# A change to a kernel

A Trainium2 kernel in raw Bass for eight cores. Each change is traced through the code before it is run; then its result is given, and at the end why.

## The inputs

From the reference program:

~~~python
kernel_name = 'mk_adaln_d1_jaxref_2048_c56ccb'
def setup_inputs(seed: int = 0):
    np.random.seed(seed)
    _w = jnp.asarray
    def _L0_attn_setup():
        import jax, jax.numpy as jnp
        import numpy as np
        HIDDEN = 2048
        N_HEADS = 16
        N_KV = 8
        HEAD_DIM = HIDDEN // N_HEADS
        GROUPS = N_HEADS // N_KV
        N_LAYERS = 28
        key = jax.random.key(seed)
        k0, k1, k2, k3, k4 = jax.random.split(key, 5)
        std = HIDDEN ** (-0.5)
        o_std = (2 * N_LAYERS) ** (-0.5)
        hidden_states = jax.random.normal(k0, (1, 2048, HIDDEN), dtype=jnp.float32)
        wq = jax.random.normal(k1, (N_HEADS * HEAD_DIM, HIDDEN), dtype=jnp.float32) * std
        wk = jax.random.normal(k2, (N_KV * HEAD_DIM, HIDDEN), dtype=jnp.float32) * std
        wv = jax.random.normal(k3, (N_KV * HEAD_DIM, HIDDEN), dtype=jnp.float32) * std
        wo = jax.random.normal(k4, (HIDDEN, HIDDEN), dtype=jnp.float32) * o_std
        return {'hidden_states': hidden_states, 'wq': wq, 'wk': wk, 'wv': wv, 'wo': wo}
    _L0_attn_in = _L0_attn_setup()
    def _L0_ffn_setup():
        import jax, jax.numpy as jnp
        import numpy as np
        TOP_K = 2
        EPS = 1e-06
        key = jax.random.key(seed)
        ks = jax.random.split(key, 5)
        B, S, D, E = (4, 2048, 2048, 8)
        sd = 1.0 / np.sqrt(D)
        return {'x': jax.random.normal(ks[0], (B, S, D), jnp.float32), 'router_w': jax.random.normal(ks[1], (D, E), jnp.float32) * sd, 'router_b': jnp.zeros((E,), jnp.float32), 'expert_w': jax.random.normal(ks[2], (E, D, D), jnp.float32) * sd, 'expert_b': jnp.zeros((E, D), jnp.float32), 'proj_w': jax.random.normal(ks[3], (D, D), jnp.float32) * sd, 'proj_b': jnp.zeros((D,), jnp.float32), 'norm_w': jnp.ones((D,), jnp.float32)}
    _L0_ffn_in = _L0_ffn_setup()
    _L0_c = _w((lambda *s: np.random.randn(*s).astype(np.float32) * 0.05)(2, 2048))
    _L0_wmod = _w((lambda *s: np.random.randn(*s).astype(np.float32) * 0.05)(2048, 6 * 2048) * (2048 ** -0.5))
    _d = {
        "L0_attn_hidden_states": _L0_attn_in["hidden_states"],
        "L0_attn_wq": _L0_attn_in["wq"],
        "L0_attn_wk": _L0_attn_in["wk"],
        "L0_attn_wv": _L0_attn_in["wv"],
        "L0_attn_wo": _L0_attn_in["wo"],
        "L0_ffn_router_w": _L0_ffn_in["router_w"],
        "L0_ffn_router_b": _L0_ffn_in["router_b"],
        "L0_ffn_expert_w": _L0_ffn_in["expert_w"],
        "L0_ffn_expert_b": _L0_ffn_in["expert_b"],
        "L0_ffn_proj_w": _L0_ffn_in["proj_w"],
        "L0_ffn_proj_b": _L0_ffn_in["proj_b"],
        "L0_ffn_norm_w": _L0_ffn_in["norm_w"],
        "L0_c": _L0_c,
        "L0_wmod": _L0_wmod,
    }
    _x0 = _d["L0_attn_hidden_states"]
    _d["L0_attn_hidden_states"] = jax.random.normal(jax.random.fold_in(jax.random.key(seed), 1), (2, 4096, 2048), dtype=_x0.dtype)
    del _x0
    return _d
~~~

## The kernel

This version passes the check below. Parts that the changes do not touch are left out, as marked.

~~~python
import numpy as np
from contextlib import ExitStack
import concourse.bass as bass
import concourse.mybir as mybir
from concourse.bass_utils import run_bass_kernel_spmd
F32 = mybir.dt.float32
BF16 = mybir.dt.bfloat16
U8 = mybir.dt.uint8
I32 = mybir.dt.int32
U32 = mybir.dt.uint32
AF = mybir.ActivationFunctionType
ALU = mybir.AluOpType
AX = mybir.AxisListType.X
D = 2048
DC = 16
S = 4096
T = 1024
NG = 8
E = 8
KB = 1024
NEG_BIG = -1e30
NTC = S // 128
NB = S // 512
VW = 132
NIT = 32
STEPS = 16
MODS = (2, 3, 4, 5)
CSUM_IT = (9, 13, 17, 25)
NOV = 15
NBK = E + NOV
EC = 256
NCH = D // EC
RING = 11
NSTG = 6
NEO = 4
def _place(nc, backing, name, shape, dtype, off):
    per_part = int(np.prod(shape[1:])) * mybir.dt.size(dtype)
    limit = int(np.prod(backing.shape[1:])) * mybir.dt.size(backing.dtype)
    assert off + per_part <= limit, (name, off, per_part, limit)
    base = nc.lookup_mloc(backing).addr
    return nc.alloc_sbuf_tensor_at(name, list(shape), dtype, offset=base + off)
def build_program():
    nc = bass.Bass("TRN2", target_bir_lowering=False)
    xb = nc.dram_tensor("xb", [S, D], F32, kind="ExternalInput")
    wq_h = nc.dram_tensor("wq_h", [16, 128, DC, 128], F32, kind="ExternalInput")
    wk_t = nc.dram_tensor("wk_t", [D, 1024], F32, kind="ExternalInput")
    wv_t = nc.dram_tensor("wv_t", [D, 1024], F32, kind="ExternalInput")
    wo_h = nc.dram_tensor("wo_h", [128, DC, D], F32, kind="ExternalInput")
    router_w = nc.dram_tensor("router_w", [D, E], F32, kind="ExternalInput")
    router_b = nc.dram_tensor("router_b", [1, E], F32, kind="ExternalInput")
    expert_w = nc.dram_tensor("expert_w", [NCH, E, 128, DC, EC], F32, kind="ExternalInput")
    expert_b = nc.dram_tensor("expert_b", [E, D], F32, kind="ExternalInput")
    proj_w = nc.dram_tensor("proj_w", [128, DC, D], F32, kind="ExternalInput")
    proj_b = nc.dram_tensor("proj_b", [1, D], F32, kind="ExternalInput")
    norm_w = nc.dram_tensor("norm_w", [1, D], F32, kind="ExternalInput")
    cvec = nc.dram_tensor("cvec", [1, D], F32, kind="ExternalInput")
    wmod = nc.dram_tensor("wmod", [D, 6 * D], F32, kind="ExternalInput")
    yout = nc.dram_tensor("yout", [T, D], F32, kind="ExternalOutput")
    ks = nc.dram_tensor("ks", [NG, 128, S], BF16, kind="Internal")
    vs = nc.dram_tensor("vs", [NG, 128, NTC, VW], BF16, kind="Internal")
    x2s = nc.dram_tensor("x2s", [T, D], F32, kind="Internal")
    rows = nc.dram_tensor("rows", [2, D], F32, kind="Internal")
    xs = nc.dram_tensor("xs", [E * T, D], BF16, kind="Internal")
    h2s = nc.dram_tensor("h2s", [8, 128, DC * 128], BF16, kind="Internal")
    eo = nc.dram_tensor("eo", [NBK * 128, D], BF16, kind="Internal")
    arena = nc.alloc_sbuf_tensor("arena", [128, 201 * KB], U8)
    def at(name, shape, dtype, off):
        return _place(nc, arena, name, shape, dtype, off)
# ... lines 69 to 74 left out
    vst = at("vst", [128, 2, 4, 4, VW], BF16, 168 * KB)
# ... lines 76 to 89 left out
    before = at("before", [128, 128], BF16, 81 * KB)
# ... lines 91 to 103 left out
    xt = at("xt", [128, NBK, DC, 128], BF16, 0)
    ebc = at("ebc", [16, D], BF16, 92 * KB)
    ebf = at("ebf", [16, D], F32, 96 * KB)
    eos = at("eos", [128, NEO, EC], BF16, 96 * KB)
    wr = at("wr", [128, RING * DC * EC], BF16, 104 * KB)
    stg = at("stg", [128, NSTG, D], BF16, 168 * KB)
    ebh = at("ebh", [16, D], BF16, 193 * KB)
    ebl = at("ebl", [16, D], BF16, 0)
    slf = at("slf", [1, 2, NCH, NOV], F32, 8 * KB)
    big = at("big", [128, 2, 16, E], F32, 199 * KB)
    sli = at("sli", [1, NCH, NOV], I32, 200 * KB)
    oneh = at("oneh", [16, NBK, 128], BF16, 193 * KB)
    pws = [at("pw0", [128, 8, D], BF16, 0), at("pw1", [128, 4, D], BF16, 176 * KB),
           at("pw2", [128, 4, D], BF16, 104 * KB)]
    gb = at("gb", [128, 2, 2, D], BF16, 32 * KB)
    ct = at("ct", [128, 2, D], BF16, 48 * KB)
    cfr = at("cfr", [128, 2, DC, 128], BF16, 56 * KB)
    x2r = at("x2r", [128, 2, D], F32, 64 * KB)
    cpr = at("cpr", [128, D], F32, 80 * KB)
    h2r = at("h2r", [128, 2, DC, 128], BF16, 120 * KB)
    yt = at("yt", [128, 3, D], F32, 128 * KB)
    pb_b = at("pb_b", [128, D], F32, 152 * KB)
    s3_b = at("s3_b", [128, D], F32, 160 * KB)
    junk = at("junk", [128, 5, 512], BF16, 168 * KB)
    ident = nc.alloc_sbuf_tensor("ident", [128, 128], BF16)
    identf = nc.alloc_sbuf_tensor("identf", [128, 128], F32)
    ones_row = nc.alloc_sbuf_tensor("ones_row", [1, 128], F32)
    ones_col_bf = nc.alloc_sbuf_tensor("ones_col_bf", [128, 1], BF16)
    ones_col = nc.alloc_sbuf_tensor("ones_col", [128, 1], F32)
    ones8 = nc.alloc_sbuf_tensor("ones8", [8, 128], F32)
    dg8 = nc.alloc_sbuf_tensor("dg8", [8, 8], F32)
    km8 = nc.alloc_sbuf_tensor("km8", [8, 1], F32)
    kmx = nc.alloc_sbuf_tensor("kmx", [128, NG], F32)
    kmb = nc.alloc_sbuf_tensor("kmb", [128, NG], F32)
    qmx = nc.alloc_sbuf_tensor("qmx", [128, 8], F32)
    qg1 = nc.alloc_sbuf_tensor("qg1", [128, 1], F32)
    bt = nc.alloc_sbuf_tensor("bt", [128, 4], F32)
    sff = nc.alloc_sbuf_tensor("sff", [128, DC], F32)
    modfm = nc.alloc_sbuf_tensor("modfm", [128, 6, DC], F32)
    gsc = nc.alloc_sbuf_tensor("gsc", [128, DC], F32)
    gsc2 = nc.alloc_sbuf_tensor("gsc2", [128, DC], F32)
    bno = nc.alloc_sbuf_tensor("bno", [128, 2, 24], F32)
    bna = nc.alloc_sbuf_tensor("bna", [128, 2, 2], F32)
    st1 = nc.alloc_sbuf_tensor("st1", [128, 2, 2], F32)
    sc = nc.alloc_sbuf_tensor("sc", [1, 16], F32)
    nwfm = nc.alloc_sbuf_tensor("nwfm", [128, DC], F32)
    rcp = nc.alloc_sbuf_tensor("rcp", [128, 8], F32)
    rb_b = nc.alloc_sbuf_tensor("rb_b", [128, 8, E], F32)
    ridx = nc.alloc_sbuf_tensor("ridx", [128, 8, E], F32)
    sfm = nc.alloc_sbuf_tensor("sfm", [128, DC], BF16)
    cfm = nc.alloc_sbuf_tensor("cfm", [128, DC], F32)
    rwb = nc.alloc_sbuf_tensor("rwb", [128, DC, E], BF16)
    logits = nc.alloc_sbuf_tensor("logits", [128, 2, E], F32)
    lsc = nc.alloc_sbuf_tensor("lsc", [128, E], F32)
    lmx = nc.alloc_sbuf_tensor("lmx", [128, 1], F32)
    msc = nc.alloc_sbuf_tensor("msc", [128, 6, 8], F32)
    oh = nc.alloc_sbuf_tensor("oh", [128, 8, 2, E], F32)
    mkb = nc.alloc_sbuf_tensor("mkb", [128, 8, E], BF16)
    cumb = nc.alloc_sbuf_tensor("cumb", [128, 8, E], BF16)
    ecol = nc.alloc_sbuf_tensor("ecol", [128, E], F32)
    pcol = nc.alloc_sbuf_tensor("pcol", [128, 1], F32)
    pm = nc.alloc_sbuf_tensor("pm", [16, 4], F32)
    posx = nc.alloc_sbuf_tensor("posx", [128, 3, E], F32)
    posf = nc.alloc_sbuf_tensor("posf", [128, 8, 2], F32)
    posi = nc.alloc_sbuf_tensor("posi", [128, 8, 2], U32)
    cnt = nc.alloc_sbuf_tensor("cnt", [128, 4, E], F32)
    jv = nc.alloc_sbuf_tensor("jv", [128, 4, NOV], F32)
    gidx = nc.alloc_sbuf_tensor("gidx", [128, NOV], U32)
    pv = nc.alloc_sbuf_tensor("pv", [128, 4, 16], F32)
    eri = nc.alloc_sbuf_tensor("eri", [128, 16], U32)
    s3fm = nc.alloc_sbuf_tensor("s3fm", [128, DC], F32)
    ssq = nc.alloc_sbuf_tensor("ssq", [128, 8, 4], F32)
    rrms = nc.alloc_sbuf_tensor("rrms", [128, 8, 3], F32)
    bias_g = nc.alloc_sbuf_tensor("bias_g", [128, 2], F32)
    consts = nc.alloc_sbuf_tensor("consts", [128, 8], F32)
    P = [nc.alloc_psum_tensor(f"p{i}", [128, 512], F32) for i in range(4)]
    PS = nc.alloc_psum_tensor("ps4", [128, 4, 512], F32)
    def wo_at(jc, i):
        return wos[jc // 8][:, jc % 8, i * 512:(i + 1) * 512]
    def pw_at(dc, i):
        p, c = (0, dc) if dc < 8 else (dc // 4 - 1, dc % 4)
        return pws[p][:, c, i * 512:(i + 1) * 512]
    def u_tile(tc):
        return u_rings[tc % 4 // 2][:, tc % 2, :]
    def w_slot(n, e):
        return (n * E + e) % RING
    def last_bank(t, i):
        return PS[:, i, :] if t % 2 == 0 else P[i][:, :]
    with ExitStack() as stack:
        def sem(name):
            return stack.enter_context(nc.semaphore(name))
        s_init = sem("s_init")
# ... lines 196 to 205 left out
        s_ha = sem("s_ha")
        s_hv = sem("s_hv")
        s_hm = sem("s_hm")
        s_ones = sem("s_ones")
        s_wk = sem("s_wk")
        s_wv = sem("s_wv")
        s_kg = sem("s_kg")
# ... lines 213 to 260 left out
        s_row = sem("s_row")
        s_gab = sem("s_gab")
        s_pn = sem("s_pn")
        s_ridx = sem("s_ridx")
        s_rw = sem("s_rw")
        s_rb = sem("s_rb")
        s_lg = sem("s_lg")
        s_con = sem("s_con")
# ... lines 269 to 276 left out
        s_gi = sem("s_gi")
# ... lines 278 to 283 left out
        s_gq = sem("s_gq")
        s_xa = sem("s_xa")
        s_xv = sem("s_xv")
        s_we = [sem(f"s_we{i}") for i in range(RING)]
        s_em = sem("s_em")
        s_si = sem("s_si")
        s_eo = [sem(f"s_eo{i}") for i in range(NEO)]
# ... lines 291 to 308 left out
        def _(sp):
# ... lines 310 to 369 left out
            def spill_h2(tc):
                sp.wait_ge(s_h2, 4 * (tc + 1))
                sp.dma_start(out=bass.AP(h2s, tc * 128 * D, [[D, 128], [128, DC], [1, 128]]),
                             in_=h2[:, :, tc * 128:(tc + 1) * 128]).then_inc(s_hs, 16)
# ... lines 374 to 386 left out
                sp.wait_ge(s_xs[i], 64)
            for r in range(2):
                sp.dma_start(out=ebf[8 * r:8 * r + 8, :], in_=expert_b[:, :]).then_inc(s_ebl, 16)
            for k in range(NCH * NBK):
                n, b = k // NBK, k % NBK
                sp.wait_ge(s_si, k + 1)
                sp.dma_start(out=bass.AP(eo, b * 128 * D + n * EC, [[D, 128], [1, EC]]),
                             in_=eos[:, k % NEO, :]).then_inc(s_eo[k % NEO], 16)
            for tc in range(2):
                sp.dma_start(out=h2r[:, tc, :, :],
                             in_=bass.AP(h2s, tc * 128 * D, [[D, 128], [1, D]])).then_inc(s_h2r[tc], 16)
            sp.dma_start(out=pb_b[:, :], in_=bass.AP(proj_b, 0, [[0, 128], [1, D]])).then_inc(s_pn, 16)
            sp.dma_start(out=s3_b[:, :], in_=bass.AP(rows, D, [[0, 128], [1, D]])).then_inc(s_pn, 16)
            for tc in range(8):
                if tc >= 2:
# ... lines 402 to 408 left out
        def _(g):
# ... lines 410 to 415 left out
            g.memset(ones_row[:, :], 1.0).then_inc(s_init, 1)
            g.memset(ones_col[:, :], 1.0).then_inc(s_init, 1)
            g.memset(ones8[:, :], 1.0).then_inc(s_init, 1)
            g.memset(ones_col_bf[:, :], 1.0).then_inc(s_init, 1)
            g.memset(consts[:, 0:1], 1e-5).then_inc(s_init, 1)
            g.memset(consts[:, 1:2], 1e-6).then_inc(s_init, 1)
            g.memset(consts[:, 2:3], 1.0 / float(D)).then_inc(s_init, 1)
            g.memset(consts[:, 3:4], float(1.0 / np.sqrt(128.0))).then_inc(s_init, 1)
            g.memset(consts[:, 4:5], 1.0 / 128.0).then_inc(s_init, 1)
            g.memset(vst[:, :, :, :, 128:VW], 1.0).then_inc(s_ones, 1)
            for e in range(E):
                g.memset(ridx[:, :, e:e + 1], float(E - e)).then_inc(s_ridx, 1)
            g.dma_start(out=rwb[:, :, :], in_=bass.AP(router_w, 0, [[8, 128], [1024, DC], [1, 8]]),
                        allow_slow_non_contiguous=True).then_inc(s_rw, 16)
            for n in range(32):
                if n >= 4:
# ... lines 432 to 464 left out
            def load_head(hd):
                if hd >= 3:
                    g.wait_ge(s_qm, 2 * (hd - 3) + 2)
                g.dma_start(out=wq[:, hd % 3, :, :],
                            in_=bass.AP(wq_h, hd * 128 * 2048, [[2048, 128], [1, 2048]])).then_inc(s_wq[hd % 3], 16)
# ... lines 470 to 477 left out
                            in_=bass.AP(wo_h, i * 2 * D, [[DC * D, 128], [1, 2 * D]])).then_inc(s_wo, 16)
            def load_weights(w):
                s = w % RING
                if w >= RING:
                    g.wait_ge(s_em, NBK * ((w - RING) // E + 1))
                elif w == 0:
                    g.wait_ge(s_x2, 32)
                elif w == 8:
                    g.wait_ge(s_gq, 4 * NBK)
                g.dma_start(out=wr[:, s * DC * EC:(s + 1) * DC * EC],
                            in_=bass.AP(expert_w, w * 128 * DC * EC,
                                        [[DC * EC, 128], [1, DC * EC]])).then_inc(s_we[s], 16)
            def load_first(b):
                if b >= NSTG:
                    g.wait_ge(s_gq, 4 * (b - NSTG + 1))
                g.dma_start(out=stg[:, b % NSTG, :],
                            in_=bass.AP(xs, b * T * D, [[D, 128], [1, D]])).then_inc(s_gl[b % NSTG], 16)
            def load_further(j):
                b = E + j
                g.wait_ge(s_gq, 4 * (b - NSTG + 1))
                g.indirect_dma_start(out=stg[:, b % NSTG, :], out_offset=None, in_=xs[:, :],
                                     in_offset=bass.IndirectOffsetOnAxis(ap=gidx[:, j:j + 1], axis=0),
                                     ).then_inc(s_gl[b % NSTG], 16)
            g.wait_ge(s_z, 128)
            for tc in range(8):
# ... lines 503 to 505 left out
                                         out_offset=bass.IndirectOffsetOnAxis(ap=posi[:, tc, i:i + 1], axis=0),
                                         in_=u_tile(tc), in_offset=None).then_inc(s_sc[tc % 4], 16)
                if tc == 6:
                    load_weights(0)
                    load_weights(1)
            g.wait_ge(s_lg, 8)
            g.wait_ge(s_hs, 128)
            for i in range(4):
                g.wait_ge(s_sc[i], 64)
            for b in range(NSTG):
                load_first(b)
            load_weights(2)
            for b in range(NSTG, E):
                load_first(b)
            load_weights(3)
            g.wait_ge(s_gi, 1)
            for w in range(4, 8):
                load_weights(w)
                for j in range(4 * (w - 4), min(NOV, 4 * (w - 3))):
                    load_further(j)
            for w in range(8, NCH * E):
                load_weights(w)
            def load_proj(i):
                p, c = (0, 2 * i) if i < 4 else (i // 2 - 1, i % 2 * 2)
                g.dma_start(out=pws[p][:, c:c + 2, :],
                            in_=bass.AP(proj_w, i * 2 * D, [[DC * D, 128], [1, 2 * D]])).then_inc(s_pw, 16)
            def load_outputs(tc):
                if tc >= 2:
                    g.wait_ge(s_ct, tc - 1)
                for i in range(2):
                    g.indirect_dma_start(out=gb[:, tc % 2, i, :], out_offset=None, in_=eo[:, :],
                                         in_offset=bass.IndirectOffsetOnAxis(
                                             ap=eri[:, 2 * tc + i:2 * tc + i + 1], axis=0),
                                         ).then_inc(s_gb[tc % 2], 16)
            g.wait_ge(s_em, NBK * (NCH - 1))
            for i in range(4, 7):
                load_proj(i)
            g.wait_ge(s_em, NBK * (NCH - 1) + E)
            for i in range(4):
                load_proj(i)
            g.wait_ge(s_em, NBK * NCH)
            g.wait_ge(s_er, 1)
            for i in range(NEO):
                g.wait_ge(s_eo[i], 16 * (NCH * NBK // NEO))
            load_outputs(0)
            load_proj(7)
            for tc in range(1, 8):
                load_outputs(tc)
        @block.tensor
        def _(pe):
            def four_transposes(out, src, c0, done):
                for j in range(4):
                    ins = pe.matmul(out[:, j * 128:(j + 1) * 128], src(c0 + j), ident[:, :],
                                    start=True, stop=True)
                ins.then_inc(done, 1)
# ... lines 561 to 570 left out
            def k_norms(n):
                pe.wait_ge(s_ksq, n + 1)
                b, gg = n // 8, n % 8
                for i in range(4):
                    ins = pe.matmul(P[3][:, gg * 32 + b * 4 + i:gg * 32 + b * 4 + i + 1],
                                    ksq[:, n % 4, i * 128:(i + 1) * 128], ones_col_bf[:, 0:1],
                                    start=True, stop=True)
                ins.then_inc(s_kn, 1)
# ... lines 579 to 589 left out
            def q_norms(m):
                pe.wait_ge(s_qsq, m + 1)
                for i in range(4):
                    ins = pe.matmul(P[2][:, i:i + 1], qsq[:, i * 128:(i + 1) * 128], ones_col_bf[:, 0:1],
                                    start=True, stop=True)
                ins.then_inc(s_qn, 1)
            def bias_row(gg):
                pe.wait_ge(s_qg, gg + 1)
                pe.matmul(P[3][0:1, 0:128], qg1[:, 0:1], identf[:, :], start=True, stop=True).then_inc(s_b1, 1)
            def bias_col(gg):
                pe.wait_ge(s_b2, gg + 1)
                pe.matmul(P[3][:, 0:1], ones_row[0:1, :], sc[0:1, 0:1], start=True, stop=True).then_inc(s_b3, 1)
            def scores(u):
                n, kp = u // STEPS, u % STEPS
                gg = n // 4
                for i in range(2):
                    kc = 2 * kp + i
                    ins = pe.matmul(PS[:, u % 2 * 2 + i, :], kgs[gg % 2][:, kc * 128:(kc + 1) * 128],
                                    qu[:, n % 8, :], start=True, stop=True)
                ins.then_inc(s_st, 1)
# ... lines 610 to 620 left out
            def attn_transposes(n):
                pe.wait_ge(s_atm, n + 1)
                four_transposes(P[3], lambda qs: atm[:, qs, :], 0, s_at)
            def column_sums(v, lo, hi):
                if lo == 0:
                    pe.wait_ge(s_acc, DC * (v + 1))
                for c in range(lo, hi):
                    ins = pe.matmul(P[3][:, c:c + 1], acc[:, v % 2, c * 128:(c + 1) * 128], ones_col[:, 0:1],
                                    start=True, stop=True)
                if hi == DC:
                    ins.then_inc(s_cs, 1)
            def turn_group(n, grp):
                if grp == 0:
                    pe.wait_ge(s_u2, n + 1)
                q = 4 * n + grp
                if q >= 2:
                    pe.wait_ge(s_h2, q - 1)
                four_transposes(P[q % 2], lambda c: u_tile(n)[:, c * 128:(c + 1) * 128],
                                grp * 4, s_tp2)
            def route_tile(n):
                pe.wait_ge(s_h2, 4 * (n + 1))
                if n > 0:
                    pe.wait_ge(s_mk, n)
                for dc in range(DC):
                    ins = pe.matmul(P[2][:, 8 * n:8 * n + 8], h2[:, dc, n * 128:(n + 1) * 128], rwb[:, dc, :],
                                    start=(dc == 0), stop=(dc == DC - 1))
                ins.then_inc(s_lg, 1)
# ... lines 648 to 656 left out
            def turn_block(b):
                pe.wait_ge(s_gl[b % NSTG], 16 * (b // NSTG + 1))
                for grp in range(4):
                    q = 4 * b + grp
                    if q >= 4:
                        pe.wait_ge(s_xa if q % 2 == 0 else s_xv, (q - 4) // 2 + 1)
                    elif q == 2:
                        pe.wait_ge(s_gi, 1)
                    four_transposes(P[q % 4], lambda c: stg[:, b % NSTG, c * 128:(c + 1) * 128], 4 * grp, s_gq)
            def block_out(n, b, weights):
                k = NBK * n + b
                if k >= 4:
                    pe.wait_ge(s_si, k - 3)
                if n == 0:
                    pe.wait_ge(s_xa, 2 * (b + 1))
                    pe.wait_ge(s_xv, 2 * (b + 1))
                bank = PS[:, k % 4, 0:EC]
                for dc in range(DC):
                    pe.matmul(bank, xt[:, b, dc, :], weights(dc), start=(dc == 0), stop=False)
                if k == 0:
                    pe.wait_ge(s_eb, 1)
                pe.matmul(bank, oneh[:, b, :], ebc[:, n * EC:(n + 1) * EC], start=False, stop=True).then_inc(s_em, 1)
            def first_block(n, e):
                s = w_slot(n, e)
                pe.wait_ge(s_we[s], 16 * ((n * E + e) // RING + 1))
                block_out(n, e, lambda dc: wr[:, (s * DC + dc) * EC:(s * DC + dc + 1) * EC])
            def further_block(n, j, offset):
                v = pe.snap(offset, donate=False, min_val=0, max_val=(RING - 1) * DC * EC)
                cache = pe.get_value_cache()
                k = NBK * n + E + j
                pe.wait_ge(s_si, k - 3)
                if n == 0:
                    pe.wait_ge(s_xa, 2 * (E + j + 1))
                    pe.wait_ge(s_xv, 2 * (E + j + 1))
                bank = PS[:, k % 4, 0:EC]
                for dc in range(DC):
                    place = v + dc * EC
                    ap = wr[:, bass.ds(place, EC)]
                    pe.matmul(bank, xt[:, E + j, dc, :], ap, start=(dc == 0), stop=False)
                    low = pe.lower_ap(ap)
                    for value in ((place, place * 2) if dc else (place * 2,)):
                        pe.free_register(cache.lookup(value).val)
                    pe.free_register(type(offset)(low.regref, offset.engine))
                pe.free_register(v.val)
                pe.matmul(bank, oneh[:, E + j, :], ebc[:, n * EC:(n + 1) * EC],
                          start=False, stop=True).then_inc(s_em, 1)
            pe.wait_ge(s_init, 11)
            pe.wait_ge(s_silu, 1)
            for n in range(32):
                pe.wait_ge(s_wm[n % 4], 16 * (n // 4 + 1))
# ... lines 707 to 815 left out
            pe.wait_ge(s_wo, 128)
            pe.wait_ge(s_qnr, NIT)
            pe.wait_ge(s_rw, 16)
            pe.wait_ge(s_con, 63)
            pe.matmul(P[3][:, 136:137], before[:, :], ones_col_bf[:, 0:1], start=True, stop=True).then_inc(s_pc, 1)
            for tc in range(8):
                for i in range(4):
# ... lines 823 to 844 left out
            pe.wait_ge(s_pos, 8)
            pe.matmul(P[3][:, 128:136], ones_bf[:, :], cumb[:, 7, :], start=True, stop=True).then_inc(s_rk, 1)
            for e in range(E):
                turn_block(e)
            offs = [pe.alloc_register(f"off{j}") for j in range(NOV)]
            for n in range(NCH):
                for e in range(E):
                    first_block(n, e)
                    if n == 0:
                        for j in range(2 * e, min(NOV, 2 * e + 2)):
                            turn_block(E + j)
                if n == 0:
                    pe.wait_ge(s_gi, 2)
                pe.reg_load(offs, sli[0:1, n, :])
                for j in range(NOV):
                    further_block(n, j, offs[j])
            def turn_sum(tc, i):
                if i == 0:
                    pe.wait_ge(s_ct, tc + 1)
                if tc >= 2:
                    pe.wait_ge(s_ty, 4 * (tc - 2) + i + 1)
                four_transposes(last_bank(tc, i), lambda c: ct[:, tc % 2, c * 128:(c + 1) * 128], 4 * i, s_ctp)
            pe.wait_ge(s_si, NCH * NBK)
            for i in range(4):
                turn_sum(0, i)
# ... lines 870 to 884 left out
        def _(v):
            own = [0]
            def then(ins):
                own[0] += 1
                ins.then_inc(s_v, 1)
                v.wait_ge(s_v, own[0])
            def first_stats(tc):
                sl = tc % 2
                v.wait_ge(s_x[tc % 3], 16 * (tc // 3 + 1))
                for q4 in range(4):
                    ins = v.bn_stats(bno[:, sl, q4 * 6:(q4 + 1) * 6], xin[:, tc % 3, q4 * 512:(q4 + 1) * 512])
                then(ins)
                v.bn_aggr(bna[:, sl, :], bno[:, sl, :]).then_inc(s_va1, 1)
# ... lines 898 to 905 left out
            def first_norm_block(b):
                first_stats(4 * b)
                for tc in range(4 * b, 4 * b + 4):
                    if tc % 4 < 3:
                        first_stats(tc + 1)
                    first_norm(tc)
            def gate(vi):
                then(v.tensor_scalar(gsc[:, :], modfm[:, vi, :], 0.0, None, ALU.is_ge))
                then(v.tensor_scalar(gsc[:, :], gsc[:, :], 2.0, -1.0, ALU.mult, ALU.add))
                then(v.tensor_scalar_mul(gsc2[:, :], modfm[:, vi, :], -1.0))
                then(v.tensor_max(modfm[:, vi, :], modfm[:, vi, :], gsc2[:, :]))
                then(v.tensor_scalar_max(modfm[:, vi, :], modfm[:, vi, :], 0.25))
                v.tensor_mul(modfm[:, vi, :], modfm[:, vi, :], gsc[:, :]).then_inc(s_md, 1)
            def q_evict(m):
                if m >= 8:
                    v.wait_ge(s_st, STEPS * (m - 7))
                v.wait_ge(s_qm, m + 1)
                v.tensor_copy(qu[:, m % 8, :], P[2][:, :]).then_inc(s_qev, 1)
                v.wait_ge(s_qev, m + 1)
                v.tensor_mul(qsq[:, :], qu[:, m % 8, :], qu[:, m % 8, :]).then_inc(s_qsq, 1)
            def q_largest(m):
                v.wait_ge(s_qn, m + 1)
                v.reduce_max(qmx[:, m % 8:m % 8 + 1], P[2][:, 0:4], AX).then_inc(s_qnr, 1)
            def bias_qmax(gg):
                v.wait_ge(s_qnr, 4 * gg + 4)
                v.reduce_max(qg1[:, 0:1], qmx[:, gg % 2 * 4:gg % 2 * 4 + 4], AX).then_inc(s_qg, 1)
# ... lines 932 to 945 left out
            def sums_out(n):
                v.wait_ge(s_av, STEPS * (n + 1))
                v.tensor_copy(avs[:, 0:2, :], P[0][:, 0:258].rearrange("p (a b) -> p a b", a=2))
                v.tensor_copy(avs[:, 2:4, :], P[1][:, 0:258].rearrange("p (a b) -> p a b", a=2)).then_inc(s_avev, 1)
            def normalize(n):
                v.wait_ge(s_avev, n + 1)
                then(v.reciprocal(rcp[:, 0:4], avs[:, :, 128]))
                for qs in range(4):
                    ins = v.tensor_scalar_mul(atm[:, qs, :], avs[:, qs, 0:128], rcp[:, qs:qs + 1])
                ins.then_inc(s_atm, 1)
            def attn_out(n):
                v.wait_ge(s_at, n + 1)
                v.tensor_copy(attn_fm[:, n // 2, n % 2 * 512:(n % 2 + 1) * 512], P[3][:, :]).then_inc(s_atev, 1)
# ... lines 959 to 969 left out
            def best(lg, largest, onehot):
                then(v.reduce_max(largest, lg, AX))
                then(v.scalar_tensor_tensor(lsc[:, :], lg, largest, ridx[:, 0, :], ALU.is_equal, ALU.mult))
                then(v.reduce_max(lmx[:, :], lsc[:, :], AX))
                then(v.tensor_scalar(onehot, lsc[:, :], lmx[:, 0:1], None, ALU.is_equal))
# ... lines 975 to 995 left out
            def over(row, n):
                return row.unsqueeze(1).to_broadcast([128, n, E])
# ... lines 998 to 1015 left out
            def ring_offsets():
                then(v.tensor_add(slf[:, 0, :, :], jv[0:1, 0, :].unsqueeze(1).to_broadcast([1, NCH, NOV]),
                                  cring[:, :, :]))
                then(v.tensor_scalar(slf[:, 1, :, :], slf[:, 0, :, :], float(RING), -float(RING),
                                     ALU.is_ge, ALU.mult))
                then(v.tensor_add(slf[:, 0, :, :], slf[:, 0, :, :], slf[:, 1, :, :]))
                v.tensor_scalar_mul(sli[:, :, :], slf[:, 0, :, :], float(DC * EC)).then_inc(s_gi, 1)
# ... lines 1023 to 1033 left out
            def output_rows():
                pairs = oh[:, :, :, :].rearrange("p t i e -> p (t i) e")
                pos = posf[:, :, :].rearrange("p t i -> p (t i)")
                v.tensor_mul(big[:, 0, :, :], pairs, over(ecol[:, :], 16))
                then(v.tensor_mul(big[:, 1, :, :], pairs, over(cnt[:, 3, :], 16)))
                v.reduce_sum(pv[:, 0, :], big[:, 0, :, :], AX)
                then(v.reduce_sum(pv[:, 1, :], big[:, 1, :, :], AX))
                then(v.scalar_tensor_tensor(pv[:, 2, :], pv[:, 0, :], -float(T), pos, ALU.mult, ALU.add))
                then(v.tensor_scalar(pv[:, 1, :], pv[:, 1, :], 128.0, float((E - 1) * 128), ALU.mult, ALU.add))
                then(v.scalar_tensor_tensor(pv[:, 0, :], pv[:, 0, :], 128.0, pv[:, 1, :], ALU.mult, ALU.subtract))
                then(v.tensor_scalar(pv[:, 3, :], pv[:, 2, :], 128.0, None, ALU.is_lt))
                then(v.tensor_mul(pv[:, 0, :], pv[:, 0, :], pv[:, 3, :]))
                then(v.tensor_add(pv[:, 1, :], pv[:, 1, :], pv[:, 2, :]))
                v.tensor_add(eri[:, :], pv[:, 0, :], pv[:, 1, :]).then_inc(s_er, 1)
            v.wait_ge(s_init, 11)
            for b in range(3):
                first_norm_block(b)
                if b < 2:
# ... lines 1052 to 1131 left out
            normalize(NIT - 1)
            attn_out(NIT - 1)
            v.wait_ge(s_gab, 16)
            v.wait_ge(s_con, 63)
            v.wait_ge(s_ridx, E)
            v.wait_ge(s_rb, 16)
            v.wait_ge(s_pc, 1)
            then(v.tensor_copy(pcol[:, :], P[3][:, 136:137]))
# ... lines 1140 to 1178 left out
            for b in range(NBK):
                for grp in (1, 3):
                    q = 4 * b + grp
                    v.wait_ge(s_gq, q + 1)
                    for j in range(4):
                        c = 4 * grp + j
                        ins = v.tensor_scalar(xt[:, b, c, :], P[q % 4][:, j * 128:(j + 1) * 128],
                                              modfm[:, 4, c:c + 1], modfm[:, 3, c:c + 1], ALU.mult, ALU.add)
                    ins.then_inc(s_xv, 1)
            output_rows()
            v.wait_ge(s_sig, 1)
            then(v.tensor_scalar(msc[:, 5, :], msc[:, 4, :], -1.0, 1.0, ALU.mult, ALU.add))
            def weigh(tc):
                v.wait_ge(s_gb[tc % 2], 32 * (tc // 2 + 1))
                if tc > 0:
                    v.wait_ge(s_ct, tc)
                then(v.tensor_scalar_mul(cpr[:, :], gb[:, tc % 2, 0, :], msc[:, 4, tc:tc + 1]))
                if tc >= 2:
                    v.wait_ge(s_ctp, 4 * (tc - 1))
                v.scalar_tensor_tensor(ct[:, tc % 2, :], gb[:, tc % 2, 1, :], msc[:, 5, tc:tc + 1], cpr[:, :],
                                       ALU.mult, ALU.add).then_inc(s_ct, 1)
            def finish(tc):
                sl = tc % 3
                v.wait_ge(s_fs, tc + 1)
                then(v.reciprocal(rrms[:, tc, 2:3], rrms[:, tc, 1:2]))
                then(v.scalar_tensor_tensor(yt[:, sl, :], yt[:, sl, :], rrms[:, tc, 2:3], s3_b[:, :],
                                            ALU.mult, ALU.mult))
                v.wait_ge(s_x2r[tc % 2], 16 * (tc // 2 + 1))
                v.tensor_add(yt[:, sl, :], yt[:, sl, :], x2r[:, tc % 2, :]).then_inc(s_fo, 1)
# ... lines 1208 to 1210 left out
            for tc in range(8):
                if tc >= 3:
                    v.wait_ge(s_out[tc % 3], 16 * (tc // 3))
                for i in range(4):
                    col = slice(i * 512, (i + 1) * 512)
                    v.wait_ge(s_pm, 4 * tc + i + 1)
                    v.tensor_add(yt[:, tc % 3, col], last_bank(tc, i), pb_b[:, col]).then_inc(s_ty, 1)
                if tc + 2 < 8:
                    weigh(tc + 2)
                if tc > 0:
                    finish(tc - 1)
            finish(7)
        @block.scalar
        def _(a):
            a.wait_ge(s_init, 11)
            a.wait_ge(s_c, 16)
            a.activation(sfm[:, :], cfm[:, :], AF.Silu)
            a.activation(sff[:, :], cfm[:, :], AF.Silu).then_inc(s_silu, 1)
            def first_std(tc):
                a.wait_ge(s_va1, tc + 1)
                a.activation(st1[:, tc % 2, 1:2], bna[:, tc % 2, 1:2], AF.Sqrt,
                             bias=consts[:, 0:1]).then_inc(s_std1, 1)
# ... lines 1233 to 1236 left out
                    a.wait_ge(s_tp, DC * b + dc + 1)
                    a.copy(hown[:, b, dc, :], P[0][:, :]).then_inc(s_ha, 1)
            a.wait_ge(s_mod, 1)
            a.wait_ge(s_ones, 1)
            def store_k(n):
                a.wait_ge(s_kvev, 16 * (n // 8) + n % 8 + 1)
                a.dma_start(out=bass.AP(ks, n % 8 * 128 * S + n // 8 * 512, [[S, 128], [1, 512]]),
                            in_=kst[:, n % 4, :]).then_inc(s_kst[n % 4], 16)
            def store_v(b, hf):
                a.wait_ge(s_kvev, 16 * b + 8 + 4 * hf + 4)
                a.dma_start(out=bass.AP(vs, hf * 4 * 128 * NTC * VW + b * 4 * VW,
                                        [[NTC * VW, 128], [128 * NTC * VW, 4], [1, 4 * VW]]),
                            in_=vst[:, hf, :, :, :].rearrange("p g t w -> p g (t w)")).then_inc(s_vst[hf], 16)
# ... lines 1250 to 1300 left out
            def modulate(b):
                for grp in (0, 2):
                    q = 4 * b + grp
                    a.wait_ge(s_gq, q + 1)
                    for j in range(4):
                        c = 4 * grp + j
                        ins = a.activation(xt[:, b, c, :], P[q % 4][:, j * 128:(j + 1) * 128], AF.Identity,
                                           bias=modfm[:, 3, c:c + 1], scale=modfm[:, 4, c:c + 1])
                    ins.then_inc(s_xa, 1)
# ... lines 1310 to 1315 left out
            for n in range(NCH):
                for b in range(NBK):
                    k = NBK * n + b
                    a.wait_ge(s_em, k + 1)
                    if k >= NEO:
                        a.wait_ge(s_eo[k % NEO], 16 * (k // NEO))
                    a.activation(eos[:, k % NEO, :], PS[:, k % 4, 0:EC], AF.Silu).then_inc(s_si, 1)
                    if n == 0 and b < E:
                        for j in range(2 * b, min(NOV, 2 * b + 2)):
                            modulate(E + j)
            def sum_out(tc):
                for i in range(4):
                    if tc >= 2 and i == 0:
                        a.wait_ge(s_pm, 4 * (tc - 1))
                    a.wait_ge(s_ctp, 4 * tc + i + 1)
                    a.copy(cfr[:, tc % 2, 4 * i:4 * i + 4, :],
                           last_bank(tc, i).rearrange("p (c t) -> p c t", c=4)).then_inc(s_cf, 1)
# ... lines 1333 to 1356 left out
_NC_CACHE = {}
def _get_nc():
    if "nc" not in _NC_CACHE:
        _NC_CACHE["nc"] = build_program()
    return _NC_CACHE["nc"]
# ... lines 1362 to 1399 left out
~~~

## The check

Each version is built for the chip and then run in the instruction-level simulator with its race detector on. The run must end, and the outputs must be finite and agree with the reference within bounds. A version can fail by a data race, a semaphore race, a deadlock, NaN or inf, wrong values, a read of memory that it has not written, or a refusal by the build. The simulator fills memory that was never written with NaN and refuses most reads of bytes that still belong to an earlier tile.

## Change 1, to the kernel above

~~~diff
--- before.py
+++ after.py
@@ -28,9 +28,11 @@
 CSUM_IT = (9, 13, 17, 25)
 NOV = 15
 NBK = E + NOV
-EC = 256
+EC = 128
 NCH = D // EC
-RING = 11
+RING = 18
+NWE = 11
+NCOPY = 3
 NSTG = 6
 NEO = 4
 def _place(nc, backing, name, shape, dtype, off):
@@ -104,8 +106,9 @@
     xt = at("xt", [128, NBK, DC, 128], BF16, 0)
     ebc = at("ebc", [16, D], BF16, 92 * KB)
     ebf = at("ebf", [16, D], F32, 96 * KB)
-    eos = at("eos", [128, NEO, EC], BF16, 96 * KB)
-    wr = at("wr", [128, RING * DC * EC], BF16, 104 * KB)
+    eos = at("eos", [128, NBK, 2 * EC], BF16, 96 * KB)
+    wr = at("wr", [128, RING * DC * EC], BF16, 108 * KB)
+    wc = at("wc", [128, NCOPY, DC * EC], BF16, 180 * KB)
     stg = at("stg", [128, NSTG, D], BF16, 168 * KB)
     ebh = at("ebh", [16, D], BF16, 193 * KB)
     ebl = at("ebl", [16, D], BF16, 0)
@@ -113,18 +116,18 @@
     big = at("big", [128, 2, 16, E], F32, 199 * KB)
     sli = at("sli", [1, NCH, NOV], I32, 200 * KB)
     oneh = at("oneh", [16, NBK, 128], BF16, 193 * KB)
-    pws = [at("pw0", [128, 8, D], BF16, 0), at("pw1", [128, 4, D], BF16, 176 * KB),
-           at("pw2", [128, 4, D], BF16, 104 * KB)]
+    pws = [at("pw0", [128, 8, D], BF16, 0), at("pw1", [128, 4, D], BF16, 116 * KB),
+           at("pw2", [128, 4, D], BF16, 132 * KB)]
     gb = at("gb", [128, 2, 2, D], BF16, 32 * KB)
     ct = at("ct", [128, 2, D], BF16, 48 * KB)
     cfr = at("cfr", [128, 2, DC, 128], BF16, 56 * KB)
     x2r = at("x2r", [128, 2, D], F32, 64 * KB)
     cpr = at("cpr", [128, D], F32, 80 * KB)
-    h2r = at("h2r", [128, 2, DC, 128], BF16, 120 * KB)
-    yt = at("yt", [128, 3, D], F32, 128 * KB)
-    pb_b = at("pb_b", [128, D], F32, 152 * KB)
-    s3_b = at("s3_b", [128, D], F32, 160 * KB)
-    junk = at("junk", [128, 5, 512], BF16, 168 * KB)
+    h2r = at("h2r", [128, 2, DC, 128], BF16, 193 * KB)
+    yt = at("yt", [128, 3, D], F32, 148 * KB)
+    pb_b = at("pb_b", [128, D], F32, 172 * KB)
+    s3_b = at("s3_b", [128, D], F32, 180 * KB)
+    junk = at("junk", [128, 5, 512], BF16, 188 * KB)
     ident = nc.alloc_sbuf_tensor("ident", [128, 128], BF16)
     identf = nc.alloc_sbuf_tensor("identf", [128, 128], F32)
     ones_row = nc.alloc_sbuf_tensor("ones_row", [1, 128], F32)
@@ -206,7 +209,6 @@
         s_ha = sem("s_ha")
         s_hv = sem("s_hv")
         s_hm = sem("s_hm")
-        s_ones = sem("s_ones")
         s_wk = sem("s_wk")
         s_wv = sem("s_wv")
         s_kg = sem("s_kg")
@@ -261,7 +263,6 @@
         s_row = sem("s_row")
         s_gab = sem("s_gab")
         s_pn = sem("s_pn")
-        s_ridx = sem("s_ridx")
         s_rw = sem("s_rw")
         s_rb = sem("s_rb")
         s_lg = sem("s_lg")
@@ -284,7 +285,8 @@
         s_gq = sem("s_gq")
         s_xa = sem("s_xa")
         s_xv = sem("s_xv")
-        s_we = [sem(f"s_we{i}") for i in range(RING)]
+        s_we = [sem(f"s_we{i}") for i in range(NWE)]
+        s_cp = sem("s_cp")
         s_em = sem("s_em")
         s_si = sem("s_si")
         s_eo = [sem(f"s_eo{i}") for i in range(NEO)]
@@ -387,11 +389,11 @@
                 sp.wait_ge(s_xs[i], 64)
             for r in range(2):
                 sp.dma_start(out=ebf[8 * r:8 * r + 8, :], in_=expert_b[:, :]).then_inc(s_ebl, 16)
-            for k in range(NCH * NBK):
-                n, b = k // NBK, k % NBK
-                sp.wait_ge(s_si, k + 1)
-                sp.dma_start(out=bass.AP(eo, b * 128 * D + n * EC, [[D, 128], [1, EC]]),
-                             in_=eos[:, k % NEO, :]).then_inc(s_eo[k % NEO], 16)
+            for m in range(NCH // 2 * NBK):
+                n, b = m // NBK, m % NBK
+                sp.wait_ge(s_si, NBK * (2 * n + 1) + b + 1)
+                sp.dma_start(out=bass.AP(eo, b * 128 * D + n * 2 * EC, [[D, 128], [1, 2 * EC]]),
+                             in_=eos[:, b, :]).then_inc(s_eo[m % NEO], 16)
             for tc in range(2):
                 sp.dma_start(out=h2r[:, tc, :, :],
                              in_=bass.AP(h2s, tc * 128 * D, [[D, 128], [1, D]])).then_inc(s_h2r[tc], 16)
@@ -422,9 +424,9 @@
             g.memset(consts[:, 2:3], 1.0 / float(D)).then_inc(s_init, 1)
             g.memset(consts[:, 3:4], float(1.0 / np.sqrt(128.0))).then_inc(s_init, 1)
             g.memset(consts[:, 4:5], 1.0 / 128.0).then_inc(s_init, 1)
-            g.memset(vst[:, :, :, :, 128:VW], 1.0).then_inc(s_ones, 1)
+            g.memset(vst[:, :, :, :, 128:VW], 1.0).then_inc(s_init, 1)
             for e in range(E):
-                g.memset(ridx[:, :, e:e + 1], float(E - e)).then_inc(s_ridx, 1)
+                g.memset(ridx[:, :, e:e + 1], float(E - e)).then_inc(s_init, 1)
             g.dma_start(out=rwb[:, :, :], in_=bass.AP(router_w, 0, [[8, 128], [1024, DC], [1, 8]]),
                         allow_slow_non_contiguous=True).then_inc(s_rw, 16)
             for n in range(32):
@@ -478,15 +480,19 @@
                             in_=bass.AP(wo_h, i * 2 * D, [[DC * D, 128], [1, 2 * D]])).then_inc(s_wo, 16)
             def load_weights(w):
                 s = w % RING
+                if w >= NWE:
+                    g.wait_ge(s_we[w % NWE], 16 * (w // NWE))
                 if w >= RING:
-                    g.wait_ge(s_em, NBK * ((w - RING) // E + 1))
+                    n, e = (w - RING) // E, (w - RING) % E
+                    g.wait_ge(s_em, NBK * n + e + 1)
+                    g.wait_ge(s_cp, NOV * (n + 1))
                 elif w == 0:
                     g.wait_ge(s_x2, 32)
-                elif w == 8:
+                elif w == 15:
                     g.wait_ge(s_gq, 4 * NBK)
                 g.dma_start(out=wr[:, s * DC * EC:(s + 1) * DC * EC],
                             in_=bass.AP(expert_w, w * 128 * DC * EC,
-                                        [[DC * EC, 128], [1, DC * EC]])).then_inc(s_we[s], 16)
+                                        [[DC * EC, 128], [1, DC * EC]])).then_inc(s_we[w % NWE], 16)
             def load_first(b):
                 if b >= NSTG:
                     g.wait_ge(s_gq, 4 * (b - NSTG + 1))
@@ -506,24 +512,26 @@
                                          out_offset=bass.IndirectOffsetOnAxis(ap=posi[:, tc, i:i + 1], axis=0),
                                          in_=u_tile(tc), in_offset=None).then_inc(s_sc[tc % 4], 16)
                 if tc == 6:
-                    load_weights(0)
-                    load_weights(1)
+                    for w in range(4):
+                        load_weights(w)
             g.wait_ge(s_lg, 8)
             g.wait_ge(s_hs, 128)
             for i in range(4):
                 g.wait_ge(s_sc[i], 64)
             for b in range(NSTG):
                 load_first(b)
-            load_weights(2)
+            for w in range(4, 6):
+                load_weights(w)
             for b in range(NSTG, E):
                 load_first(b)
-            load_weights(3)
+            for w in range(6, 8):
+                load_weights(w)
             g.wait_ge(s_gi, 1)
-            for w in range(4, 8):
+            for w in range(8, 14):
                 load_weights(w)
-                for j in range(4 * (w - 4), min(NOV, 4 * (w - 3))):
+                for j in range(3 * (w - 8), min(NOV, 3 * (w - 7))):
                     load_further(j)
-            for w in range(8, NCH * E):
+            for w in range(14, NCH * E):
                 load_weights(w)
             def load_proj(i):
                 p, c = (0, 2 * i) if i < 4 else (i // 2 - 1, i % 2 * 2)
@@ -538,7 +546,8 @@
                                              ap=eri[:, 2 * tc + i:2 * tc + i + 1], axis=0),
                                          ).then_inc(s_gb[tc % 2], 16)
             g.wait_ge(s_em, NBK * (NCH - 1))
-            for i in range(4, 7):
+            g.wait_ge(s_cp, NOV * (NCH - 1))
+            for i in range(4, 8):
                 load_proj(i)
             g.wait_ge(s_em, NBK * (NCH - 1) + E)
             for i in range(4):
@@ -546,10 +555,8 @@
             g.wait_ge(s_em, NBK * NCH)
             g.wait_ge(s_er, 1)
             for i in range(NEO):
-                g.wait_ge(s_eo[i], 16 * (NCH * NBK // NEO))
-            load_outputs(0)
-            load_proj(7)
-            for tc in range(1, 8):
+                g.wait_ge(s_eo[i], 16 * (NCH * NBK // 2 // NEO))
+            for tc in range(8):
                 load_outputs(tc)
         @block.tensor
         def _(pe):
@@ -677,30 +684,14 @@
                     pe.wait_ge(s_eb, 1)
                 pe.matmul(bank, oneh[:, b, :], ebc[:, n * EC:(n + 1) * EC], start=False, stop=True).then_inc(s_em, 1)
             def first_block(n, e):
-                s = w_slot(n, e)
-                pe.wait_ge(s_we[s], 16 * ((n * E + e) // RING + 1))
+                w, s = n * E + e, w_slot(n, e)
+                pe.wait_ge(s_we[w % NWE], 16 * (w // NWE + 1))
                 block_out(n, e, lambda dc: wr[:, (s * DC + dc) * EC:(s * DC + dc + 1) * EC])
-            def further_block(n, j, offset):
-                v = pe.snap(offset, donate=False, min_val=0, max_val=(RING - 1) * DC * EC)
-                cache = pe.get_value_cache()
-                k = NBK * n + E + j
-                pe.wait_ge(s_si, k - 3)
-                if n == 0:
-                    pe.wait_ge(s_xa, 2 * (E + j + 1))
-                    pe.wait_ge(s_xv, 2 * (E + j + 1))
-                bank = PS[:, k % 4, 0:EC]
-                for dc in range(DC):
-                    place = v + dc * EC
-                    ap = wr[:, bass.ds(place, EC)]
-                    pe.matmul(bank, xt[:, E + j, dc, :], ap, start=(dc == 0), stop=False)
-                    low = pe.lower_ap(ap)
-                    for value in ((place, place * 2) if dc else (place * 2,)):
-                        pe.free_register(cache.lookup(value).val)
-                    pe.free_register(type(offset)(low.regref, offset.engine))
-                pe.free_register(v.val)
-                pe.matmul(bank, oneh[:, E + j, :], ebc[:, n * EC:(n + 1) * EC],
-                          start=False, stop=True).then_inc(s_em, 1)
-            pe.wait_ge(s_init, 11)
+            def further_block(n, j):
+                c = NOV * n + j
+                pe.wait_ge(s_cp, c + 1)
+                block_out(n, E + j, lambda dc: wc[:, c % NCOPY, dc * EC:(dc + 1) * EC])
+            pe.wait_ge(s_init, 20)
             pe.wait_ge(s_silu, 1)
             for n in range(32):
                 pe.wait_ge(s_wm[n % 4], 16 * (n // 4 + 1))
@@ -816,7 +807,7 @@
             pe.wait_ge(s_wo, 128)
             pe.wait_ge(s_qnr, NIT)
             pe.wait_ge(s_rw, 16)
-            pe.wait_ge(s_con, 63)
+            pe.wait_ge(s_con, 71)
             pe.matmul(P[3][:, 136:137], before[:, :], ones_col_bf[:, 0:1], start=True, stop=True).then_inc(s_pc, 1)
             for tc in range(8):
                 for i in range(4):
@@ -846,18 +837,14 @@
             pe.matmul(P[3][:, 128:136], ones_bf[:, :], cumb[:, 7, :], start=True, stop=True).then_inc(s_rk, 1)
             for e in range(E):
                 turn_block(e)
-            offs = [pe.alloc_register(f"off{j}") for j in range(NOV)]
             for n in range(NCH):
                 for e in range(E):
                     first_block(n, e)
                     if n == 0:
                         for j in range(2 * e, min(NOV, 2 * e + 2)):
                             turn_block(E + j)
-                if n == 0:
-                    pe.wait_ge(s_gi, 2)
-                pe.reg_load(offs, sli[0:1, n, :])
                 for j in range(NOV):
-                    further_block(n, j, offs[j])
+                    further_block(n, j)
             def turn_sum(tc, i):
                 if i == 0:
                     pe.wait_ge(s_ct, tc + 1)
@@ -1045,7 +1032,7 @@
                 then(v.tensor_mul(pv[:, 0, :], pv[:, 0, :], pv[:, 3, :]))
                 then(v.tensor_add(pv[:, 1, :], pv[:, 1, :], pv[:, 2, :]))
                 v.tensor_add(eri[:, :], pv[:, 0, :], pv[:, 1, :]).then_inc(s_er, 1)
-            v.wait_ge(s_init, 11)
+            v.wait_ge(s_init, 20)
             for b in range(3):
                 first_norm_block(b)
                 if b < 2:
@@ -1132,8 +1119,7 @@
             normalize(NIT - 1)
             attn_out(NIT - 1)
             v.wait_ge(s_gab, 16)
-            v.wait_ge(s_con, 63)
-            v.wait_ge(s_ridx, E)
+            v.wait_ge(s_con, 71)
             v.wait_ge(s_rb, 16)
             v.wait_ge(s_pc, 1)
             then(v.tensor_copy(pcol[:, :], P[3][:, 136:137]))
@@ -1186,6 +1172,24 @@
                                               modfm[:, 4, c:c + 1], modfm[:, 3, c:c + 1], ALU.mult, ALU.add)
                     ins.then_inc(s_xv, 1)
             output_rows()
+            offs = [v.alloc_register(f"off{j}") for j in range(NOV)]
+            cache = v.get_value_cache()
+            v.wait_ge(s_gi, 2)
+            for n in range(NCH):
+                v.reg_load(offs, sli[0:1, n, :])
+                for w in range(n * E, (n + 1) * E):
+                    v.wait_ge(s_we[w % NWE], 16 * (w // NWE + 1))
+                for j in range(NOV):
+                    c = NOV * n + j
+                    if c >= NCOPY:
+                        v.wait_ge(s_em, NBK * ((c - NCOPY) // NOV) + E + (c - NCOPY) % NOV + 1)
+                    place = v.snap(offs[j], donate=False, min_val=0, max_val=(RING - 1) * DC * EC)
+                    tile = wr[:, bass.ds(place, DC * EC)]
+                    v.tensor_copy(wc[:, c % NCOPY, :], tile).then_inc(s_cp, 1)
+                    low = v.lower_ap(tile)
+                    v.free_register(cache.lookup(place * 2).val)
+                    v.free_register(type(offs[j])(low.regref, offs[j].engine))
+                    v.free_register(place.val)
             v.wait_ge(s_sig, 1)
             then(v.tensor_scalar(msc[:, 5, :], msc[:, 4, :], -1.0, 1.0, ALU.mult, ALU.add))
             def weigh(tc):
@@ -1222,7 +1226,7 @@
             finish(7)
         @block.scalar
         def _(a):
-            a.wait_ge(s_init, 11)
+            a.wait_ge(s_init, 20)
             a.wait_ge(s_c, 16)
             a.activation(sfm[:, :], cfm[:, :], AF.Silu)
             a.activation(sff[:, :], cfm[:, :], AF.Silu).then_inc(s_silu, 1)
@@ -1237,7 +1241,6 @@
                     a.wait_ge(s_tp, DC * b + dc + 1)
                     a.copy(hown[:, b, dc, :], P[0][:, :]).then_inc(s_ha, 1)
             a.wait_ge(s_mod, 1)
-            a.wait_ge(s_ones, 1)
             def store_k(n):
                 a.wait_ge(s_kvev, 16 * (n // 8) + n % 8 + 1)
                 a.dma_start(out=bass.AP(ks, n % 8 * 128 * S + n // 8 * 512, [[S, 128], [1, 512]]),
@@ -1317,9 +1320,11 @@
                 for b in range(NBK):
                     k = NBK * n + b
                     a.wait_ge(s_em, k + 1)
-                    if k >= NEO:
-                        a.wait_ge(s_eo[k % NEO], 16 * (k // NEO))
-                    a.activation(eos[:, k % NEO, :], PS[:, k % 4, 0:EC], AF.Silu).then_inc(s_si, 1)
+                    if n >= 2 and n % 2 == 0:
+                        m = NBK * (n // 2 - 1) + b
+                        a.wait_ge(s_eo[m % NEO], 16 * (m // NEO + 1))
+                    a.activation(eos[:, b, n % 2 * EC:(n % 2 + 1) * EC], PS[:, k % 4, 0:EC],
+                                 AF.Silu).then_inc(s_si, 1)
                     if n == 0 and b < E:
                         for j in range(2 * b, min(NOV, 2 * b + 2)):
                             modulate(E + j)
~~~

### Trace

1. Hunks in order.
- Constants: `EC` 256 to 128, so `NCH` is 16; `RING` 18; new `NWE = 11`, `NCOPY = 3`.
- Arena: `eos` becomes `[128, NBK, 2*EC]` at 96 KB, `wr` moves to 108 KB, `wc` is new at 180 KB; `pw1`, `pw2`, `h2r`, `yt`, `pb_b`, `s3_b`, `junk` move.
- `s_ones` and `s_ridx` fold into `s_init` (11 to 20); `s_we` has 11 entries; `s_cp` is new.
- Sync: one `eo` store per block per pair of chunks, on `s_eo[m % NEO]`.
- GpSimd: memset increments, `load_weights` gates, load order, `load_proj(7)` earlier, final `s_eo` count.
- Tensor: `further_block` reads `wc`; the register loads go; `s_con` 63 to 71.
- Vector: copies from `wr` at register offsets into `wc`.
- Scalar: `eos` indexing and its `s_eo` wait.

2. Does the new arena overlap itself among live buffers? `wr` is 18*16*128*2 = 73728 bytes, 108 to 180 KB, 4 KB a slot. `wc` is 3*4096 = 12288, 180 to 192 KB. `eos` is 23*256*2 = 11776, ending at 107.5 KB. `stg` covers 168 to 192 KB, thus slots 15 to 17 and all of `wc`. Slot 15 is first loaded at `elif w == 15: g.wait_ge(s_gq, 4 * NBK)`, after all transposes. Vector reaches the copies after its `xt` loop, whose last wait is `s_gq` 92. Both close. `ebf` under `eos` is consumed before `s_eb`, which PE needs for its first `s_em`.

3. `sli` is 16*15*4 = 960 bytes at 200 KB, inside the 201 KB arena. `slf` grows to 1920 bytes at 8 KB, over chunks 0 to 7 of `xt` block 2. The second half of `slf` is last read by a `then(...)` add, so Vector has waited for it before its own writes to chunks 4 to 7. PE turns block 2 only after `s_xv` counts that Vector raises later. The placement and fill of `cring` lie in left-out lines (the fill in routing_constants); the step of 8 in `s_con` agrees with 8 more chunks.

4. Is `s_init` 20 reachable? The old total 11, plus the `vst` memset, plus 8 `ridx` memsets is 20, all by GpSimd without a foreign wait among the printed lines. Scalar and Vector both wait for 20, replacing the removed waits.

5. Weight loads. w = 11 waits `s_we[0]` at 16, so loads sharing a semaphore never fly together. w = 18 (slot 0) has n, e = 0, 0: it waits `s_em` 1 and `s_cp` 15. Middle: w = 66, w-18 = 48, n = 6, e = 0: `s_em` 139, `s_cp` 105. Last: w = 127, w-18 = 109, n = 13, e = 5: `s_em` 305, `s_cp` 210. The first block and every copy of the old chunk are therefore complete.

6. Can this lock? Vector's copies for chunk n wait for weights up to 8n+7, whose loads need at most the copies of chunk n-2. At the start, w 8 to 12 bring `load_further` 0 to 14 in threes; the last needs `s_gq` 68, which PE supplies after first blocks that use weights 0 to 4, already requested. w = 15 then needs `s_gq` 92, with all its gathers issued before it. No cycle appears.

7. Early loads: w 0 to 3 at `tc == 6` now cover 108 to 124 KB where two old slots covered 104 to 120, and w 6, 7 reach 140 KB before `s_gi`. Whether `u_rings` or `h2` still lives at 120 to 124 KB is in left-out lines, so this remains a doubt, not a finding.

8. Copies: `c >= NCOPY` waits the `s_em` of further block c-3. c = 3: `s_em` 9, the block with j = 0. c = 15 (n = 1, j = 0): (12//15, 12%15) gives 0+8+12+1 = 21, block j = 12. PE waits `s_cp` c+1. The offsets are at most 17*2048 elements, matching `wr`; bf16 SBUF to SBUF is legal for Vector. `sli` is guarded by `v.wait_ge(s_gi, 2)`.

9. Tail. Chunk 15 occupies w 120 to 127, slots 12 to 17, 0, 1. `pw1` and `pw2` cover 116 to 148 KB, slots 2 to 9. Their load waits `s_em` 345 and `s_cp` 225, so chunk 14 (slots 4 to 11) is done. `h2r` at 193 to 201 KB overlies `oneh`, `big` and `sli`; Sync reaches it after `s_si` 368, after every matmul and copy. `pb_b` and `s3_b` follow the same wait. `yt` and `junk` are written after the expert phase.

10. `eos` stores. m = 0 waits `s_si` 24, m = 1 waits 25, m = 4 waits 28, m = 22 waits 46, m = 183 waits 368; the data are written by then. Bank reuse on `PS[:, k % 4]` still follows `s_si`.

11. Is the `s_eo` wait sound? In the old code Scalar waited `s_eo[k % NEO]` at `16 * (k // NEO)` before writing block k, so store k could not be issued until store k-4 had finished. In the new code Scalar has no wait for `n` = 0 or 1, and Sync waits only for `s_si`. Stores 0, 4, 8, 12, 16, 20 all increment `s_eo[0]`, and nothing makes store 4 wait for store 0. Sync's issue order does not help: the Trainium skill's page on DMA says completion is not FIFO per issuing engine, and that two DMAs in flight on one semaphore can fill each other's count.

12. First trip of the wait: n = 2, b = 0, m = 0, `a.wait_ge(s_eo[0], 16)`. Every `s_si` of chunk 1 may already stand at 46, so stores 0 to 22 may be in flight. Sixteen can be made up of increments of store 0 and store 4, or of store 4 alone. Scalar may then write `eos[:, 0, 0:128]` while store 0 still reads it. Does some other wait order them? GpSimd's `s_eo` totals come at the end, 16*46 each, sound but too late. Middle, n = 8, b = 10: m = 79, `s_eo[3]` at 320, while stores 83, 87, 91 may also be in flight. The weights received the guard `s_we[w % NWE]`; the stores received none. The finding stands.

13. Weighing: the intermediate `s_eo` waits can be met by different DMAs' increments, in the structure of every run from n = 2 onward. It implies a possible data race on `eos`, but the wait itself is the ambiguous object. The early weight placement of step 7 is only a possibility. The copies, ring and tail close. The forecast is a semaphore race on `s_eo`.

Verdict before the run: it fails with a semaphore race (chance of passing: 12 in 100).

### Result

The version failed with a semaphore race.

~~~text
SemaphoreRace: Activation (I-28966) waits for semaphore $230 s_eo0 >= 16, which can be met by SP (I-402) (incremented it to 16) and also by SP (I-442) (incremented it to 96): on hardware the wait may pass after either.
~~~

## Trying a fix

Steps 11 and 12 found this fault. I-402 is store 0, which brings `s_eo0` to 16; I-442, forty instructions later, is store 20, whose sixth increment brings it to 96. Sync must wait for store `m - NEO` before it issues store `m`.

~~~diff
--- before.py
+++ after.py
@@ -393,4 +393,6 @@
                 n, b = m // NBK, m % NBK
                 sp.wait_ge(s_si, NBK * (2 * n + 1) + b + 1)
+                if m >= NEO:
+                    sp.wait_ge(s_eo[m % NEO], 16 * (m // NEO))
                 sp.dma_start(out=bass.AP(eo, b * 128 * D + n * 2 * EC, [[D, 128], [1, 2 * EC]]),
                              in_=eos[:, b, :]).then_inc(s_eo[m % NEO], 16)
~~~

Store m now follows the full count of store m-4, so the Scalar wait at `16 * (m // NEO + 1)` has one meaning, and its later increments are ordered after those it counts. Store 183 waits for 720 of the final 736. The new waits depend only on stores already issued, so they add no cycle. The remaining risk is a hidden fault in the left-out lines, such as the early weights at 120 to 124 KB. Chance of passing: 86 in 100.

The patched version passed the check.

The run confirms that the semaphore race is gone and that the early weights at 120 to 124 KB raise no fault in the simulator; the patched version was not run on a chip. The patch cures the fault. It gives up the overlap between stores that share a semaphore, and while Sync waits it also holds back later stores. One semaphore per block would also remove the race, but needs 19 more of the core's 256 semaphores. The message already places `s_eo0` at number 230, and the semaphores named after `s_eo` are in left-out lines, so whether 19 more fit is open.

## Why change 1 failed

The deciding rule is in the message and on the Trainium skill's DMA page: transfers in flight together on one semaphore complete in no guaranteed order and can fill each other's count.

In the passing kernel Scalar's `a.wait_ge(s_eo[k % NEO], 16 * (k // NEO))` held back the write, hence the store, of block k until store k-4 had landed.

On a chip the early wait could let Scalar overwrite `eos[:, 0, 0:128]` while store 0 still reads it: real harm, if the timing falls so; not run there.

The trace in hindsight. The cause was reached; steps 11 and 12 decided it and hold. Step 3 leaned on left-out lines for `cring` and its fill, step 2 likely on them for the order from `ebf` to `s_eb`, and step 7 left open whether `u_rings` or `h2` still lives at 120 to 124 KB. The patched version keeps those placements and passes, so in the simulator these doubts are settled. The possible overwrite of `eos` named in step 13 has the same cause and is closed by the same wait.

To carry over. When a change to buffering moves or drops the buffer writer's wait that also paced the DMAs on a shared semaphore, list every increment that may be in flight at each intermediate wait; a count such as 16 names one transfer only if the next one on that semaphore cannot start before it lands.
